# A change to a kernel

A Trainium2 kernel in raw Bass. Each change is traced through the code before it is run; then its result is given, and at the end why.

## The inputs

From the reference program:

~~~python
kernel_name = 'mk_macaron_d1_jaxref_r8_01b902'
~~~

The reference program's inputs, by name, type and shape:

~~~text
L0_attn_x: float32 [1, 1024, 256]
L0_attn_ln1_g: float32 [256]
L0_attn_ln1_b: float32 [256]
L0_attn_ln2_g: float32 [256]
L0_attn_ln2_b: float32 [256]
L0_attn_tm_g: float32 [256]
L0_attn_tm_b: float32 [256]
L0_attn_time_decay: float32 [256]
L0_attn_time_first: float32 [256]
L0_attn_Wk: float32 [256, 256]
L0_attn_Wv: float32 [256, 256]
L0_attn_Wr: float32 [256, 256]
L0_attn_Wo: float32 [256, 256]
L0_attn_bo: float32 [256]
L0_attn_cm_g: float32 [256]
L0_attn_cm_b: float32 [256]
L0_attn_Wck: float32 [256, 1024]
L0_attn_Wcv: float32 [1024, 256]
L0_attn_Wcr: float32 [256, 256]
L0_ffn_norm1_w: float32 [256]
L0_ffn_norm2_w: float32 [256]
L0_ffn_wq: float32 [256, 2048]
L0_ffn_wk: float32 [256, 512]
L0_ffn_wv: float32 [256, 512]
L0_ffn_wo: float32 [2048, 256]
L0_ffn_gate_w: float32 [256, 8]
L0_ffn_w1: float32 [8, 256, 512]
L0_ffn_w3: float32 [8, 256, 512]
L0_ffn_w2: float32 [8, 512, 256]
~~~

## The kernel

This version passes the check below. Parts that the changes do not touch are left out, as marked.

~~~python
from contextlib import ExitStack
import numpy as np
import concourse.bass as bass
from concourse import mybir
F32 = mybir.dt.float32
F32R = mybir.dt.float32r
BF16 = mybir.dt.bfloat16
F16 = mybir.dt.float16
I32 = mybir.dt.int32
U32 = mybir.dt.uint32
ALU = mybir.AluOpType
ACT = mybir.ActivationFunctionType
# ... lines 13 to 15 left out
NT, DC = T // P, D // P
HEADS, KVH, HD = 16, 4, 128
REP = HEADS // KVH
# ... lines 19 to 24 left out
HALF = 512
# ... lines 26 to 46 left out
def group_order(more, opening=False, carry=False):
    steps = {}
    def add(engine, step, us, place, *before):
        steps[step] = (engine, us, place + DUE.get(step[0], 0.0), [x for x in before if x in steps])
    blocks = [("kk", 1, DUE["q1"] - DUE["q1_each"])] if opening else []
    blocks += [("q1", k, DUE["q1"] + DUE["q1_each"] * k) for k in range(REP)]
    if more:
        blocks += [("q0", k, DUE["q0"] + DUE["q0_each"] * k) for k in range(REP)] + [("k", 0, 6.9), ("k", 1, 7.1)]
# ... lines 55 to 67 left out
    for i in range(NT + (EARLY if more else 0)):
        for hd in range(REP if i >= EARLY else 0):
            w = (i % NT + 1) * P
            add("PE", ("scores", i, hd), scores_us(w), i - 0.8 + 0.2 * hd, ("scores", i, hd - 1), ("scores", i - 1, REP - 1),
                ("turn", i - 2, i - 2), ("exp", i - 2, hd))
            add("DVE", ("max", i, hd), 0.08 + w / 990, i - 0.8 + 0.2 * hd, ("scores", i, hd), ("max", i, hd - 1),
                ("max", i - 1, REP - 1), ("attn_low", i - 4, 0))
            add("ACT", ("exp", i, hd), 0.24 + w / 1200, i - 0.8 + 0.2 * hd, ("max", i, hd), ("exp", i, hd - 1),
                ("exp", i - 1, REP - 1))
        if i >= NT:
            continue
        for j in range(i + 1):
# ... lines 80 to 82 left out
            bank, ring = m_of.get(m - 2, (-1, -1)), m_of.get(m - 3, (-1, -1))
            last = m_of.get(m - 1, (-1, -1))
            add("PE", ("turn", i, j), 0.44, at, ("exp", i, REP - 1), ("low", *bank), ("values", *ring), ("turn", *last))
# ... lines 86 to 90 left out
        if not more and i == NT - 1:
            for t in range(NT):
                at = NT - 1 + (t + 1) / NT
                add("PE", ("hT", t, 0), 0.22, at, ("added", t, 1), ("exp", NT - 1, REP - 1), ("hT", t - 1, 0), ("hT_out", t - 3, 0))
                add("ACT", ("hT_out", t, 0), 0.33, at, ("hT", t, 0), ("hT_out", t - 1, 0))
                add("PE", ("gate", t, 0), 0.25, at, ("hT_out", t, 0), ("gate", t - 1, 0))
    for n, (w, k, at) in enumerate(blocks):
        before = [(what, *blocks[n - 1][:2]) for what in ("project", "crossed", "straight", "rotated")] if n else [None] * 4
        two = [(what, *blocks[n - 2][:2]) for what in ("rotated",)] if n > 1 else [None]
        free = {"kk": None, "q1": None, "q0": ("scores", 3, REP - 1), "k": ("scores", NT - 1, REP - 1)}[w]
        add("PE", ("project", w, k), 1.39, at, before[0], free, ("w_split", 0, 0) if w in ("q0", "k") else None)
        add("ACT", ("crossed", w, k), 1.22, at, ("project", w, k), before[1], two[0])
        add("DVE", ("straight", w, k), 0.6, at, ("crossed", w, k), before[2])
        add("Pool", ("rotated", w, k), 5.34, at, ("crossed", w, k), ("straight", w, k), before[3])
        if (w, k) == ("q1", REP - 1) and more:
            add("Pool", ("w_split", 0, 0), 5.4, at + 0.1, ("project", w, k), ("rotated", w, k))
    if opening:
        for t in range(4, NT):
# ... lines 109 to 111 left out
            add("ACT", ("v_high", t, 0), 0.6, place, ("v", t, 0), ("v_high", t - 1, 0))
            add("DVE", ("v_low", t, 0), 0.69, place, ("v_high", t, 0), ("v_low", t - 1, 0))
            for i in range(t, NT):
                later.append((("values", i, t), ("v_low", t, 0)))
        later += [(("values", 1, 0), ("v_low", 6, 0)), (("scores", 4, 0), ("v_low", 5, 0))]
    for step in steps:
        if step[0] == "scores" and step[1] == 4:
            later.append((step, ("rotated", "q1", step[2])))
        if step[:2] == ("scores", NT):
            later += [(step, ("rotated", "q0", hd)) for hd in range(REP)] + [(step, ("rotated", "k", 0))]
    for step, before in later:
        steps[step][3].append(before)
    leaves = {"scores": ["exp"], "project": ["straight"], "v": ["v_low"]}
    free_at = dict.fromkeys(("PE", "ACT", "DVE", "Pool"), 0.0)
    done, orders, slots = {}, {e: [] for e in free_at}, []
    while len(done) < len(steps):
        best = None
        for step, (engine, us, at, before) in steps.items():
            if step in done or any(x not in done for x in before):
                continue
            start = max([free_at[engine]] + [done[x] + (HOP if steps[x][0] != engine else 0.07 * (engine != "PE")) for x in before])
            if step[0] in leaves and len(slots) >= 2:
                user = slots[-2]
                left = [(what, *user[1:]) for what in leaves[user[0]]]
                if any(x not in done for x in left):
                    continue
                start = max([start] + [done[x] + HOP for x in left])
            rank = (max(start, free_at[engine] + SLACK[engine]), at, start)
            if best is None or rank < best[0]:
                best = (rank, start, step)
        _, start, step = best
        engine, us, _, _ = steps[step]
        done[step] = free_at[engine] = start + us
        orders[engine].append(step)
        if step[0] in leaves:
            slots.append(step)
    return orders, max(done.values())
EARLY = 2
def scores_at(i):
    w = (i + 1) * P
    if w <= HALF:
        return 0, [(0, w)]
    if w - HALF > P:
        return 0, [(0, HALF), (HALF, w)]
    return HALF - w // 2, [(0, w // 2), (w // 2, w)]
DUE = {"q1": 0.52, "q1_each": 0.55, "q0": 12.79, "q0_each": -0.87, "scores": -0.1, "max": 3.51, "exp": -10.28,
       "turn": 0.18, "high": -18.47, "low": 9.71, "values": 14.03, "attn_high": 10.81, "attn_low": 8.77, "out": 2.86,
       "added": -8.89, "project": 0.44, "crossed": 3.72, "straight": -8.98, "rotated": -8.26}
SLACK = {"PE": 0.08, "ACT": 0.49, "DVE": 0, "Pool": 0.19}
def slot_users(order):
    found, n, last = {}, 0, [None, None]
    for step in order["PE"]:
        if step[0] in ("scores", "project") or step == ("v", NT - 1, 0):
            found[step] = (n % 2, last[n % 2])
            last[n % 2] = step
            n += 1
    return found, last
_first = [("k", 0)] + [("q0", k) for k in range(REP)]
V_BANK = [4, 5, 7, 6, 1, 3, 7]
# ... lines 171 to 201 stand in the diff
C_TOKEN = C_SLOT + NS * E
C_CHOICE = C_TOKEN + NT
C_SPARE = C_CHOICE + TOPK * NT
C_PLACE = C_SPARE + NS
C_LEFT = C_PLACE + P
C_TILE = C_LEFT + NT
C_ALL = C_TILE + 24
CHOICES = TOPK * NT
def constants():
    inv = (1.0 / THETA ** (np.arange(0, HD, 2, dtype=np.float32) / np.float32(HD))).astype(np.float32)
    ang = np.arange(T, dtype=np.float32)[None, :] * inv[:, None]
    cos, sin = np.cos(ang).astype(np.float32), np.sin(ang).astype(np.float32)
    rope = np.concatenate([np.concatenate([cos, cos]), np.concatenate([-sin, sin])], axis=1)
    ident = np.eye(P, dtype=np.float32)
    r = np.arange(P)
    mask = np.where(r[None, :] <= r[:, None], 0.0, -BIG).astype(np.float32)
    before = (r[:, None] < r[None, :]).astype(np.float32) / P
    small = np.zeros((P, C_ALL), np.float32)
    e = np.arange(E)
    small[:, C_KEY:C_KEY + E] = E - e
    small[:, C_THR:C_THR + E * E] = np.tile(np.where(e == 0, -1, e), E)
    small[:, C_BEFORE:C_BEFORE + E * E] = (e[None, :] < e[:, None]).ravel()
    small[:, C_SLOT:C_TOKEN] = np.repeat(np.arange(NS), E)
    small[:, C_TOKEN:C_CHOICE] = r[:, None] + P * np.arange(NT)
    small[:, C_CHOICE:C_SPARE] = 1 + r[:, None] + P * np.arange(CHOICES)
    small[:, C_SPARE:C_PLACE] = T + r[:, None]
    small[:, C_PLACE:C_LEFT] = -r[None, :] / P
    small[:, C_TILE:C_TILE + NS] = ROUND + np.arange(NS)
    small[:, C_LEFT:C_TILE] = T - 1 - r[:, None] - P * np.arange(NT)
    return {
        "c_rope": np.ascontiguousarray(rope, np.float32),
        "c_square": np.ascontiguousarray(np.concatenate([ident, mask, before], axis=1)),
        "c_small": small,
    }
def macaron(nc, a, out, scratch):
    rows_dram, sum_dram = scratch
    sums = [sum_dram, out.rearrange("a t d -> (a t) d")]
    with ExitStack() as ctx:
        def sb(name, shape, dt=F32, c=ctx):
            return c.enter_context(nc.sbuf_tensor(name, shape, dt))
        def sem(name):
            return ctx.enter_context(nc.semaphore(name))
        ps = ctx.enter_context(nc.psum_tensor("ps", [P, 8, 512], F32))
        h = sb("h", [P, NT, D])
        rope = sb("rope", [P, 2, T])
        with ExitStack() as phase:
            sb("x_place", [P, NT, D], c=phase)
            xs = sb("xs", [P, 2, D], c=phase)
            ys = sb("ys", [P, 2, D], c=phase)
            xsT = sb("xsT", [P, 2, 2, DC, P], F32R, c=phase)
            hid = sb("hid", [P, 2, F], c=phase)
            hidT = sb("hidT", [P, 2, F], c=phase)
        with ExitStack() as phase:
            sb("x_place_too", [P, 2 * NT, D], c=phase)
            cr_high = sb("cr_high", [P, DC, D], F32R, c=phase)
            u = sb("u", [P, D], c=phase)
            vmix = sb("vmix", [P, DC], c=phase)
            keep = sb("keep", [P, DC], c=phase)
            moment = sb("moment", [P, 4, NT, 2], c=phase)
# ... lines 261 to 272 left out
        square = sb("square", [P, 3, P])
        ident = square[:, 0, :]
        square16 = sb("square16", [P, 3, P], BF16)
        ones16 = sb("ones16", [P, P], BF16)
        ones16x4 = ones16[:].rearrange("p (o n) -> p o n", o=1).broadcast_to([P, 4, P])
# ... lines 278 to 294 left out
        with ExitStack() as phase:
# ... lines 296 to 299 left out
            straight = sb("straight", [P, 2, HALF], c=phase)
            crossed = sb("crossed", [P, 2, HALF], c=phase)
# ... lines 302 to 313 left out
        wv_in = straight
# ... lines 315 to 325 left out
            both = sb("both", [P, NT, E], BF16, c=phase)
# ... lines 327 to 355 left out
        with ExitStack() as phase:
# ... lines 357 to 367 left out
            kT_high = sb("kT_high", [P, IC, HALF], F32R, c=phase)
            kT_low = sb("kT_low", [P, IC, HALF], F32R, c=phase)
# ... lines 370 to 379 left out
        crossed4 = [crossed[:, 0, :], crossed[:, 1, :], probs[:, 0, 2, EARLY * P:EARLY * P + HALF],
                    probs[:, 0, 0, EARLY * P:EARLY * P + HALF]]
        straight4 = probs[:, 1, :, EARLY * P:EARLY * P + HALF]
        N1, N2, TMG, TMB, CMG, CMB, TF, TD = range(8)
        OUTER, FIRST_NORM, INNER, LAST_NORM = range(4)
        S = {}
        for name in (
            "square_in consts_in x_in x_read bd_ready onehot_ready ys_low x_sum x_ready stored scales_ready y_dve first_key rope_late x_in_last cols_in n1_in rope_in saved_late qkv_in wo_in saved base_in spare_in halved halves_in added ids_ready "
            "h_ready owner_ready dve_step consts_ready var_ready std_ready y_ready turned xT_ready "
            "w_split wo_split projected_qk v_done_ps wv_in wv_high wv_low cross_ready straight_ready rotated qk_ready v_high v_low "
            "sines_in qk_sum qk_high "
# ... lines 391 to 416 left out
        def softmax_n(gg, i, hd):
            if gg % KVH == 0 and i < EARLY:
                return gg * SOFT + (hd * EARLY + i if hd < REP else EARLY * REP)
# ... lines 420 to 422 left out
        class Group:
            def __init__(self, f, g, order):
# ... lines 425 to 427 left out
                self.qk0 = 10 * KVH * f + (0 if first else len(_first) + 10 * g + (1 if g else 0))
                self.qk = {}
                for step in order["PE"]:
                    if step[0] == "project":
                        self.qk[step[1:]] = len(self.qk)
            def slot(self, step):
                return self.users[step][0]
            def v_bank(self, t):
                return V_BANK[t] if t < len(V_BANK) else 2 * self.slot(("v", t, 0))
            def terms(self, block):
# ... lines 438 to 440 left out
                r = self.qk0 - len(_first) * (self.gg // KVH + 1) + n
                return straight[:, r % 2, :], crossed[:, r % 2, :]
# ... lines 443 to 446 left out
        def qk_place(what, k):
            if what in ("k", "kk"):
                return REP * HD, k, keysT[:, :, k * HALF:(k + 1) * HALF]
            half = int(what[1])
            return k * HD, half, queriesT[:, :, k, half * HALF:(half + 1) * HALF]
        block = ctx.enter_context(nc.Block())
        @block.sync
        def _(sp):
# ... lines 455 to 466 left out
            def attention_weights(f):
                def load(g, first=False):
# ... lines 469 to 471 left out
                    if first:
                        sp.dma_start(square[:], a["c_square"].rearrange("p (k n) -> p k n", k=3)).then_inc(S["square_in"], 16)
# ... lines 474 to 477 left out
                        sp.dma_start(rope[:, :, 0:HALF], rope_dram[:, :, 0:HALF]).then_inc(S["rope_in"], 16)
                    if g == 0:
                        sp.dma_start(wv_in[:], wv_d).then_inc(S["wv_in"], 16)
                    if first:
                        sp.dma_start(rope[:, :, HALF:], rope_dram[:, :, HALF:]).then_inc(S["rope_late"], 16)
# ... lines 483 to 553 left out
        def _(pool):
# ... lines 555 to 560 left out
            def group(f, g, order):
                grp = Group(f, g, order)
                for what, i, k in order["Pool"]:
# ... lines 564 to 569 left out
                    _, half, dst = qk_place(i, k)
                    n, (direct, across) = grp.qk_n((i, k)), grp.terms((i, k))
                    pool.wait_ge(S["cross_ready"], n + 1)
                    r = n - len(_first) * (f + 1)
                    pool.tensor_tensor(across, across, rope[:, 1, half * HALF:(half + 1) * HALF], ALU.mult
# ... lines 575 to 611 left out
            def attention(f):
# ... lines 613 to 617 left out
                pool.wait_ge(S["qk_ready"], 10 * KVH * f + len(_first))
                pool.wait_ge(S["h_ready"], NT * (f + 1))
                pool.wait_ge(S["consts_ready"], 1)
# ... lines 621 to 658 left out
        def _(act):
# ... lines 660 to 664 left out
            def group(f, g, order):
                grp = Group(f, g, order)
                gg = grp.gg
                for what, i, k in order["ACT"]:
                    if what == "crossed":
                        n, (_, across), s = grp.qk_n((i, k)), grp.terms((i, k)), grp.slot(("project", i, k))
                        scale = SCALE if i in ("k", "kk") else 1.0
                        act.wait_ge(S["projected_qk"], n + 1)
                        if order is FIRST and grp.qk[i, k] >= 4:
                            act.wait_ge(S["qk_sum"], len(_first) * f + grp.qk[i, k] - 3)
# ... lines 675 to 683 left out
                    if what == "qk_high":
                        (direct, _), (_, _, dst) = grp.terms((i, k)), qk_place(i, k)
                        act.wait_ge(S["qk_sum"], len(_first) * f + grp.qk[i, k] + 1)
                        act.activation(dst[:, 0], direct, ACT.Copy).then_inc(S["qk_high"], 1)
                    if what == "late_sqrt":
                        stream_sqrt(1)
                        act.activation(half[:, 1:2], half[:, 0:1], ACT.Exp)
                    if what == "late_y":
                        take_y(f, i)
                    if what == "late_high":
                        token_high(f, 1, i)
                    if what == "v_high":
                        act.wait_ge(S["v_done_ps"], NT * f + i + 1)
                        act.activation(values[:, 0, i, :], ps[:, grp.v_bank(i), :], ACT.Copy).then_inc(S["v_high"], 1)
                    if what == "exp":
                        n, w, slot_n = softmax_n(gg, i, k), (i % NT + 1) * P, grp.slot(("scores", i, k))
                        m, r = (i % 2) * REP + k, (i % 4) * REP + k
                        at, _ = scores_at(i % NT)
# ... lines 702 to 737 left out
            def token_high(f, half, c):
                act.wait_ge(S["n1_in"], 16)
                act.wait_ge(S["turned"], NT * f + 4 * half + 4)
                act.activation(tokT[:, 0, c, half * HALF:(half + 1) * HALF], ps[:, 2 * c + half, :], ACT.Copy,
# ... lines 742 to 877 left out
            def take(half):
                act.wait_ge(S["z_turned"], 1 + half)
                for c in range(DC):
                    act.activation(xT[:, c, 1 + half * HALF:1 + (half + 1) * HALF], ps[:, 4 + 2 * half + c, :], ACT.Identity,
                                   scale=cols[:, c, TMG:TMG + 1], bias=cols[:, c, TMB:TMB + 1]).then_inc(S["xT_taken"], 1)
            def mix_shifted(half):
                place = slice(half * HALF, (half + 1) * HALF)
# ... lines 885 to 890 left out
            def high(half):
                for c in range(DC):
                    place = slice(1 + half * HALF, 1 + (half + 1) * HALF)
# ... lines 894 to 971 left out
        def _(dve):
            steps = [0]
            def link(ins):
                steps[0] += 1
                ins.then_inc(S["dve_step"], 1)
                dve.wait_ge(S["dve_step"], steps[0])
            n_std = [0]
            late = [0]
            def stream_norms(half):
                n_std[0] += 1
                cols4 = slice(4 * half, 4 * half + 4)
                for t in range(4 * half, 4 * half + 4):
                    last = dve.bn_aggr(meanvar[:, t, :], stats[:, t, :])
                link(last)
                link(dve.tensor_scalar(var[:, 0, cols4], meanvar[:, cols4, 1], EPS, None, ALU.add))
                link(dve.reciprocal(std[:, 0, cols4], var[:, 0, cols4]))
                link(dve.tensor_tensor(var[:, 1, cols4], meanvar[:, cols4, 1], std[:, 0, cols4], ALU.mult))
                dve.tensor_scalar(var[:, 1, cols4], var[:, 1, cols4], EPS, None, ALU.add).then_inc(S["var_ready"], 1)
                return n_std[0]
            def scales(half, n):
                cols4 = slice(4 * half, 4 * half + 4)
                dve.wait_ge(S["std_ready"], n)
                link(dve.reciprocal(rstd[:, :, cols4], std[:, :, cols4]))
                link(dve.tensor_tensor(std[:, 0, cols4], rstd[:, 0, cols4], rstd[:, 1, cols4], ALU.mult))
                dve.scalar_tensor_tensor(out=std[:, 1, cols4], in0=meanvar[:, cols4, 0], scalar=-1.0, in1=std[:, 0, cols4],
                                         op0=ALU.mult, op1=ALU.mult).then_inc(S["scales_ready"], 1)
            def take_h(t):
                dve.tensor_scalar(h[:, t, :], x[:, t, :], meanvar[:, t, 0:1], rstd[:, 0, t:t + 1],
                                  ALU.subtract, ALU.mult).then_inc(S["h_ready"], 1)
            def token_low(f, half, c):
                place = slice(half * HALF, (half + 1) * HALF)
                dve.wait_ge(S["n1_in"], 16)
                dve.wait_ge(S["tokT_high"], 4 * f + 2 * half + c + 1)
                dve.scalar_tensor_tensor(
                    out=tokT[:, 1, c, place], in0=ps[:, 2 * c + half, :], scalar=cols[:, c, N1:N1 + 1],
                    in1=tokT[:, 0, c, place].bitcast(F32), op0=ALU.mult, op1=ALU.subtract).then_inc(S["xT_ready"], 2)
            def value_weights(f):
                dve.wait_ge(S["wv_high"], f + 1)
                dve.tensor_tensor(w_v[:, 1], wv_in[:], w_v[:, 0].bitcast(F32), ALU.subtract).then_inc(S["wv_low"], 1)
            dve.memset(ones[:], 1.0)
            dve.memset(causal[:, 0:T - P], 0.0)
            dve.memset(half[:], 0.5)
            link(dve.memset(ones16[:], 1.0 / P))
            def attention(f):
                if f == 0:
                    dve.wait_ge(S["x_in"], 16)
                    for t in range(NT // 2):
                        last = dve.bn_stats(stats[:, t, :], x[:, t, :])
                    link(last)
                    scales(0, stream_norms(0))
                    for t in range(Y_DVE):
                        dve.tensor_scalar(y[:, t, :], x[:, t, :], meanvar[:, t, 0:1], std[:, 0, t:t + 1],
                                          ALU.subtract, ALU.mult).then_inc(S["y_dve"], 1)
                    dve.wait_ge(S["first_key"], 1)
                    dve.tensor_tensor(w_qkv[:, 1, :, REP * HD:], w_in[:, :, REP * HD:], w_qkv[:, 0, :, REP * HD:].bitcast(F32),
                                      ALU.subtract).then_inc(S["first_key"], 1)
                    for t in range(NT // 2):
                        take_h(t)
                    for c in range(DC):
                        token_low(f, 0, c)
                    dve.wait_ge(S["x_in_last"], 16)
                    for t in range(NT // 2, NT):
# ... lines 1034 to 1046 stand in the diff
                    dve.wait_ge(S["consts_in"], 16 * 2)
                    dve.wait_ge(S["cols_in"], 16 * 7)
                    dve.tensor_copy(token_ids[:], small[:, C_TOKEN:C_CHOICE]).then_inc(S["ids_ready"], 1)
                    for c in range(DC):
                        dve.tensor_scalar(gate[:, c, :], gate[:, c, :], cols[:, c, N2:N2 + 1], None, ALU.mult
                                          ).then_inc(S["gate_ready"], 1)
                for g in range(1, KVH - 1):
                    group(f, g, ORDERS[True])
                group(f, KVH - 1, ORDERS[False])
                dve.wait_ge(S["out_added"], REP * NT * KVH * (f + 1))
            def group(f, g, order):
                grp = Group(f, g, order)
                gg = grp.gg
                for what, i, k in order["DVE"]:
                    if what == "straight":
                        n, (direct, _), s = grp.qk_n((i, k)), grp.terms((i, k)), grp.slot(("project", i, k))
                        _, half, _ = qk_place(i, k)
                        dve.wait_ge(S["cross_ready"], n + 1)
                        if order is FIRST and grp.qk[i, k] >= 4:
                            dve.wait_ge(S["qk_ready"], n - 3)
                        dve.scalar_tensor_tensor(out=direct, in0=ps[:, 2 * s, :],
                                                 scalar=SCALE if i in ("k", "kk") else 1.0,
                                                 in1=rope[:, 0, half * HALF:(half + 1) * HALF],
                                                 op0=ALU.mult, op1=ALU.mult).then_inc(S["straight_ready"], 1)
                    if what == "times_sines":
                        n, (_, across) = grp.qk_n((i, k)), grp.terms((i, k))
                        dve.tensor_tensor(across, across, rope[:, 1, 0:HALF], ALU.mult).then_inc(S["sines_in"], 1)
                    if what == "qk_sum":
                        n, (direct, across) = grp.qk_n((i, k)), grp.terms((i, k))
                        dve.wait_ge(S["sines_in"], len(_first) * f + grp.qk[i, k] + 1)
                        dve.wait_ge(S["straight_ready"], n + 1)
                        dve.tensor_tensor(direct, direct, across, ALU.add).then_inc(S["qk_sum"], 1)
                    if what == "qk_low":
                        n, (direct, _), (_, _, dst) = grp.qk_n((i, k)), grp.terms((i, k)), qk_place(i, k)
# ... lines 1081 to 1086 stand in the diff
                        take_h(i)
                    if what == "late_low":
                        token_low(f, 1, i)
                    if what == "v_low":
                        dve.wait_ge(S["v_high"], NT * f + i + 1)
                        dve.tensor_tensor(values[:, 1, i, :], ps[:, grp.v_bank(i), :], values[:, 0, i, :].bitcast(F32), ALU.subtract
                                          ).then_inc(S["v_low"], 1)
                    if what == "max":
                        s, w, m = 2 * grp.slot(("scores", i, k)), (i % NT + 1) * P, (i % 2) * REP + k
                        dve.wait_ge(S["scores_ready"], softmax_n(gg, i, k) + 1)
                        at, _ = scores_at(i % NT)
                        row = ps[:, s:s + 2, :].rearrange("p b n -> p (b n)")[:, at:at + w]
                        dve.tensor_tensor_reduce(out=row, in0=row, in1=causal[:, T - w:T], scale=-1.0, scalar=LARGEST,
                                                 op0=ALU.add, op1=ALU.min, accum_out=negmax[:, m:m + 1]
                                                 ).then_inc(S["max_ready"], 1)
                    if what == "low":
                        m = turns_before(i) + k
                        dve.wait_ge(S["probsT_high"], TURNS * gg + m + 1)
                        dve.tensor_tensor(probsT[:, m % 3, 1, :], ps[:, 4 + m % 2, :], probsT[:, m % 3, 0, :].bitcast(F32),
                                          ALU.subtract).then_inc(S["probsT_low"], 1)
                    if what == "attn_low":
                        m = (i % 4) * REP
                        dve.wait_ge(S["attnT_high"], NT * gg + i + 1)
                        dve.tensor_tensor(attnT[:, i % 2, 1, :], ps[:, 6 + i % 2, :], attnT[:, i % 2, 0, :].bitcast(F32),
                                          ALU.subtract).then_inc(S["attnT_low"], 1)
                        dve.reciprocal(rowinv[:, m:m + REP], rowsum[:, m:m + REP]).then_inc(S["rowinv_ready"], 1)
                    if what == "added":
                        m = (i % 4) * REP
                        dve.wait_ge(S["rowinv_ready"], NT * gg + i + 1)
                        dve.wait_ge(S["out_ps"], 2 * (NT * gg + i) + k + 1)
                        for hd in (2 * k, 2 * k + 1):
                            if hd:
                                dve.wait_ge(S["out_added"], REP * (NT * gg + i) + hd)
                            dve.scalar_tensor_tensor(out=h[:, i % NT, :], in0=ps[:, out_bank(i, k, order), (hd % 2) * D:(hd % 2 + 1) * D],
                                                     scalar=rowinv[:, m + hd:m + hd + 1], in1=h[:, i % NT, :],
                                                     op0=ALU.mult, op1=ALU.add).then_inc(S["out_added"], 1)
                        if k == 1 and order is ORDERS[False] and i >= 0:
                            dve.wait_ge(S["out_added"], REP * (NT * gg + i + 1))
                            dve.scalar_tensor_tensor(out=w_in[:, 0, 0:D], in0=h[:, i, :], scalar=1.0 / D, in1=h[:, i, :],
                                                     op0=ALU.mult, op1=ALU.mult, accum_out=var[:, 1, i:i + 1]
                                                     ).then_inc(S["squared"], 1)
            def route(f):
                bc = lambda ap: ap.rearrange("p (t o) -> p t o", o=1).broadcast_to([P, NT, E])
                keys = small[:, C_KEY:C_KEY + E].rearrange("p (o e) -> p o e", o=1).broadcast_to([P, NT, E])
                dve.wait_ge(S["logits_ps"], f + 1)
                logits = ps[:, 3, 0:NT * E].rearrange("p (t e) -> p t e", t=NT)
                for k in range(TOPK):
                    src = logits if k == 0 else work[:]
                    if k == 1:
                        n_std[0] += 1
                        dve.wait_ge(S["std_ready"], n_std[0])
                        dve.reciprocal(rstd[:, 0:1, :], std[:, 0:1, :]).then_inc(S["rstd_ready"], 1)
                        link(dve.scalar_tensor_tensor(out=work[:], in0=pick[:, 0], scalar=-BIG, in1=logits,
                                                      op0=ALU.mult, op1=ALU.add))
                    link(dve.tensor_reduce(top[:, k, :], src, AX.X, ALU.max))
                    link(dve.tensor_tensor(pick[:, k], src, bc(top[:, k, :]), ALU.is_equal))
                    link(dve.tensor_tensor(pick[:, k], pick[:, k], keys, ALU.mult))
                    link(dve.tensor_reduce(key[:], pick[:, k], AX.X, ALU.max))
                    link(dve.tensor_tensor(pick[:, k], pick[:, k], bc(key[:]), ALU.is_equal))
                dve.tensor_tensor(both[:], pick[:, 0], pick[:, 1], ALU.add).then_inc(S["pick_ready"], 1)
# ... lines 1147 to 1316 left out
            def mix(half):
                place, next_place = slice(half * HALF, (half + 1) * HALF), slice(1 + half * HALF, 1 + (half + 1) * HALF)
# ... lines 1319 to 1346 left out
            def low(half):
                place = slice(1 + half * HALF, 1 + (half + 1) * HALF)
# ... lines 1349 to 1374 left out
            def rwkv():
# ... lines 1376 to 1399 left out
                def gated(n, step):
                    dve.wait_ge(S["dve_step"], step)
# ... lines 1402 to 1430 left out
                for c in range(DC):
                    last = dve.tensor_tensor(Wvg[:, c, :], ps[:, c, 0:D], Wvg[:, c, :], ALU.mult)
                last.then_inc(S["z_sum"], 1)
                value_weight_low(1)
                edge_low()
                dve.wait_ge(S["vs_ps"], 1)
                dve.tensor_copy(vmix[:], ps[:, 2, 0:DC]).then_inc(S["vmix_ready"], 1)
                mix(1)
                dve.wait_ge(S["u_done"], 1)
                link(dve.tensor_tensor(u[:], ps[:, 3, 0:D], rows[:, 4, :], ALU.add))
                wide = u[:].rearrange("p (o d) -> p o d", o=1).broadcast_to([P, 2, D])
                g0 = gate(0)
                g1 = gate(1)
                gated(0, g0)
                gated(1, g1)
                dve.wait_ge(S["r_used"], 2)
                moments(INNER, h, range(0, 4))
                c0 = spread(INNER, 0)
                step = centred(INNER, h, 2, range(0, 4))
                g2 = gate(2)
                invert(INNER, 0, c0)
                dve.wait_ge(S["dve_step"], step)
                d0 = affine(INNER, 0, 3, 0)
                g3 = gate(3)
                invert(LAST_NORM, 0, d0)
                shift(LAST_NORM, 0)
                gated(2, g2)
                gated(3, g3)
                dve.wait_ge(S["r_used"], 4)
                moments(INNER, h, range(4, NT))
                c1 = spread(INNER, 1)
                low(0)
                step = centred(INNER, h, 2, range(4, NT))
                squares(0)
                invert(INNER, 1, c1)
                dve.wait_ge(S["dve_step"], step)
                d1 = affine(INNER, 0, 3, 1)
                add_h(0)
                add_h(1)
                invert(LAST_NORM, 1, d1)
                shift(LAST_NORM, 1)
                gated_value(0)
                gated_value(1)
                low(1)
                gated_value(2)
                add_h(2)
                add_h(3)
                link(gated_value(3))
                squares(1)
                first_half = stream_norms(0)
                dve.wait_ge(S["w_split"], 2 * KVH + 1)
                dve.tensor_tensor(w_qkv[:, 1], w_in[:], w_qkv[:, 0].bitcast(F32), ALU.subtract).then_inc(S["w_split"], 1)
                scales(0, first_half)
                gated_value(4)
                for t in range(NT // 2):
                    take_h(t)
                gated_value(5)
                for c in range(DC):
                    token_low(1, 0, c)
# ... lines 1490 to 1496 stand in the diff
            attention(1)
            moe(1)
        @block.tensor
        def _(pe):
# ... lines 1501 to 1506 stand in the diff
                else:
                    pe.wait_ge(S["y_ready"], NT * f + t + 1 - Y_DVE)
                for c in range(DC):
                    last = pe.transpose(ps[:, 2 * c + t // 4, (t % 4) * P:(t % 4 + 1) * P], y[:, t, c * P:(c + 1) * P], ident)
                last.then_inc(S["turned"], 1)
            def attention(f):
                if f == 0:
                    pe.wait_ge(S["dve_step"], 1)
                    spin(OPENING_SPINS[0])
                    pe.wait_ge(S["square_in"], 16)
                    for t in range(NT // 2):
                        turn_tokens(f, t)
                    spin(OPENING_SPINS[1])
                pe.wait_ge(S["xT_ready"], NT * f + 4)
                group(f, 0, FIRST)
                group(f, 0, SECOND)
                for g in range(1, KVH - 1):
                    group(f, g, ORDERS[True])
                group(f, KVH - 1, ORDERS[False])
            def products(dst, lhsT, rhs, start, stop):
                pe.matmul(dst, lhsT[0], rhs[0], start=start, stop=False)
                pe.matmul(dst, lhsT[1], rhs[0], start=False, stop=False)
                return pe.matmul(dst, lhsT[0], rhs[1], start=False, stop=stop)
            def parts(tensor, *index):
                index += (slice(None),) * (len(tensor.shape) - 2 - len(index))
                return [tensor[(slice(None), part) + index] for part in range(2)]
            def group(f, g, order):
                grp = Group(f, g, order)
                gg = grp.gg
                every = slice(None)
                for step in order["PE"]:
                    what, i, k = step
                    if step in grp.users:
                        (s, user), of = grp.users[step], grp
                        if user is None and order is not FIRST:
                            of = Group(f, 0, FIRST) if g == 0 else Group(f, g - 1, SECOND if g == 1 else ORDERS[True])
                            user = of.last[s]
                        if user is not None and user[0] == "scores":
                            pe.wait_ge(S["exp_done"], softmax_n(of.gg, user[1], user[2]) + 1)
                        elif user is not None and user[0] == "v":
# ... lines 1547 to 1552 stand in the diff
                        if i == 0:
                            pe.wait_ge(S["wv_low"], f + 1)
                            if f:
                                pe.wait_ge(S["cv_used"], NT)
                        if i == 4:
                            pe.wait_ge(S["xT_ready"], NT * (f + 1))
                        if i == 6:
                            pe.wait_ge(S["v_low"], NT * f + 3)
                        for c in range(DC):
                            last = products(ps[:, grp.v_bank(i), :], parts(tokT, c, slice(i * P, (i + 1) * P)), parts(w_v, c),
                                            c == 0, c == DC - 1)
                        last.then_inc(S["v_done_ps"], 1)
                    if what == "project":
                        if order is FIRST and i == "k" and f == 0:
                            pe.wait_ge(S["first_key"], 2)
                        else:
                            pe.wait_ge(S["w_split"], 2 * (gg + (1 if i in ("q1", "kk") or order is FIRST else 2)))
                        col, half, _ = qk_place(i, k)
                        for c in range(DC):
                            last = products(ps[:, 2 * s, :], parts(w_qkv, c, slice(col, col + HD)),
                                            parts(tokT, c, slice(half * HALF, (half + 1) * HALF)), c == 0, c == DC - 1)
                        last.then_inc(S["projected_qk"], 1)
                    if what == "scores":
                        if order is FIRST and i == 0:
                            pe.wait_ge(S["qk_ready"], 10 * gg + k + 2)
                        elif i % NT == 0 and k == 0 and order is not FIRST:
                            pe.wait_ge(S["qk_ready"], 10 * (gg + i // NT) + 5)
                        if i == 4:
                            pe.wait_ge(S["qk_ready"], 10 * gg + 6 + k + 1)
                            if g == 0:
                                pe.wait_ge(S["v_low"], NT * f + 6)
                        i %= NT
                        w = (i + 1) * P
                        q = parts(queriesT, k, slice(i * P, (i + 1) * P))
                        at, cuts = scores_at(i)
                        pair = ps[:, 2 * s:2 * s + 2, :].rearrange("p b n -> p (b n)")
                        for n, (lo, hi) in enumerate(cuts):
                            last = products(pair[:, at + lo:at + hi], q, parts(keysT, slice(lo, hi)), True, True)
                        last.then_inc(S["scores_ready"], 1)
                    if what == "turn":
                        m = turns_before(i) + k
                        if m < 2 and g == 0:
                            pe.wait_ge(S["v_low"], NT * f + m + 1)
                        if k == 0:
                            pe.wait_ge(S["exp_done"], softmax_n(gg, i, REP))
                        if m >= 2:
                            pe.wait_ge(S["probsT_low"], TURNS * gg + m - 1)
                        for hd in range(REP):
                            last = pe.transpose(ps[:, 4 + m % 2, hd * P:(hd + 1) * P],
                                                probs[:, i % 2, hd, k * P:(k + 1) * P], ident)
                        last.then_inc(S["turn_done"], 1)
                    if what == "values":
                        m = turns_before(i) + k
                        pe.wait_ge(S["probsT_low"], TURNS * gg + m + 1)
                        if g == 0 and k == i:
                            pe.wait_ge(S["v_low"], NT * f + (4, 7, 7, 7, 7, 7, 7, 8)[i])
                        if k == 0 and (g or i >= 2):
                            pe.wait_ge(S["out_added"], REP * (NT * gg + i - 1))
                        last = products(ps[:, 6 + i % 2, :], parts(values, k, slice(g * HD, (g + 1) * HD)), [probsT[:, m % 3, 0], probsT[:, m % 3, 1]],
                                        k == 0, k == i)
# ... lines 1613 to 1694 left out
            def moe(f):
                spin(SPINS[0])
                pe.wait_ge(S["pick_ready"], f + 1)
                pe.matmul(ps[:, 1, 0:NT * E], square16[:, 2, :], both[:].rearrange("p t e -> p (t e)"), start=True, stop=False)
                for s in range(1, NT):
                    pe.matmul(ps[:, 1, s * E:NT * E], ones16[:], both[:, 0:NT - s, :].rearrange("p t e -> p (t e)"),
                              start=False, stop=(s == NT - 1))
                for t in range(NT):
                    last = pe.matmul(ps[:, 1, 128:128 + E], ones16[:], both[:, t, :], start=(t == 0), stop=(t == NT - 1))
                last.then_inc(S["routing_ps"], 1)
                spin(SPINS[1])
# ... lines 1706 to 1710 left out
                spin(SPINS[2])
# ... lines 1712 to 1748 left out
            def turn_normed(n, t, bank):
                pe.wait_ge(S["z_ready"], n + 1)
                for c in range(DC):
                    last = pe.transpose(ps[:, bank + c, (t % 4) * P:(t % 4 + 1) * P], y[:, t, c * P:(c + 1) * P], ident)
# ... lines 1753 to 1775 left out
            def squares_in(th):
                for ic in range(IC):
# ... lines 1778 to 1782 left out
                    for c in range(DC):
                        place, key_of = slice(th * HALF, (th + 1) * HALF), slice(ic * P, (ic + 1) * P)
# ... lines 1785 to 1809 left out
            def rwkv():
# ... lines 1811 to 1814 left out
                spin(SPINS[3], 6)
# ... lines 1816 to 1836 left out
                spin(SPINS[4], 0)
# ... lines 1838 to 1840 left out
                spin(SPINS[5], 0)
# ... lines 1842 to 1883 left out
~~~

## The check

Each version is built for the chip and then run in the instruction-level simulator with its race detector on. The run must end, and the outputs must be finite and agree with the reference within bounds. A version can fail by a data race, a semaphore race, a deadlock, NaN or inf, wrong values, a read of memory that it has not written, or a refusal by the build. The simulator fills memory that was never written with NaN and refuses most reads of bytes that still belong to an earlier tile.

## Change 1, to the kernel above

~~~diff
--- before.py
+++ after.py
@@ -171,31 +171,32 @@
 def opening():
     pe, act, dve, pool = [], [], [], []
     blocks, early = len(_first), len(_first) + REP
+    late = range(NT // 2, NT)
+    def rotate(n):
+        return [(step, *_first[n]) for step in ("straight", "times_sines", "qk_sum")]
+    def lows(*which):
+        return [("qk_low", *_first[n]) for n in which]
     for n in range(blocks):
-        pe += [("project", *_first[n])]
-        pe += [("v", n - 1, 0)] if n in (1, 2) else []
-    pe += [("late_turn", t, 0) for t in range(NT // 2, NT)]
-    pe += [("v", 2, 0)]
-    for k in range(REP):
-        pe += [("scores", i, k) for i in range(EARLY)]
-        pe += [("v", 3 + k, 0)] if k < REP - 1 else []
-    for n in range(early):
-        act += [("crossed", *_first[n])] if n < blocks else []
-        act += [("late_sqrt", 0, 0)] if n == 0 else []
-        act += [("qk_high", *_first[n - 1])] if 0 <= n - 1 < blocks else []
-        act += [("late_y", t, 0) for t in (2 * n, 2 * n + 1)] if n in (2, 3) else []
-        act += [("late_high", c, 0) for c in range(DC)] if n == 4 else []
-        act += [("exp", i, n - 4) for i in range(EARLY) if 0 <= n - 4 < REP]
-        act += [("v_high", n - 5, 0)] if 0 <= n - 5 < 4 else []
-        dve += [("straight", *_first[n]), ("times_sines", *_first[n])] if n < blocks else []
-        dve += [("late_scales", 0, 0)] if n == 0 else []
-        dve += [("qk_sum", *_first[n])] if n < blocks else []
-        dve += [("qk_low", *_first[n - 1])] if 0 <= n - 1 < blocks else []
-        dve += [("late_low", c, 0) for c in range(DC)] if n == 4 else []
-        dve += [("late_h", NT // 2, 0)] if n == 4 else []
-        dve += [("max", i, n - 4) for i in range(EARLY) if 0 <= n - 4 < REP]
-        dve += [("v_low", n - 5, 0)] if 0 <= n - 5 < 4 else []
-        dve += [("late_h", t, 0) for t in range(NT // 2 + 1, NT)] if n == early - 2 else []
+        pe += [("project", *_first[n])] + ([("v", n - 1, 0)] if n in (1, 2) else [])
+    pe += [("spin", 6, 5), ("scores", 0, 0)] + [("late_turn", t, 0) for t in late] + [("v", 2, 0), ("scores", 1, 0), ("v", 3, 0)]
+    for k in range(1, REP):
+        pe += [("spin", 0, 5)] + [("scores", i, k) for i in range(EARLY)]
+    pe += [("v", 4, 0), ("v", 5, 0)]
+    for n in range(blocks):
+        act += [("crossed", *_first[n])]
+        act += [("qk_high", *_first[n - 1])] if 0 < n < blocks - 1 else []
+        act += [("late_sqrt", 0, 0)] if n == 2 else []
+        act += [("late_y", t, 0) for t in late] if n == 3 else []
+    act += [("qk_high", *_first[3]), ("exp", 0, 0), ("qk_high", *_first[4]), ("exp", 1, 0), ("v_high", 0, 0)]
+    act += [("exp", 0, 1), ("late_high", 0, 0), ("exp", 1, 1), ("v_high", 1, 0), ("late_high", 1, 0)]
+    act += [("exp", i, k) for k in range(2, REP) for i in range(EARLY)] + [("v_high", 2, 0), ("v_high", 3, 0)]
+    dve += rotate(0) + rotate(1) + lows(0) + [("late_norms", 0, 0)]
+    dve += rotate(2) + lows(1) + [("late_scales", 0, 0)]
+    dve += rotate(3) + lows(2) + [("late_h", NT // 2, 0), ("max", 0, 0)]
+    dve += rotate(4) + [("max", 1, 0)] + lows(3) + [("max", 0, 1), ("max", 1, 1)] + lows(4)
+    dve += [("v_low", 0, 0), ("max", 0, 2), ("late_low", 0, 0), ("max", 1, 2), ("v_low", 1, 0)]
+    dve += [("max", 0, 3), ("late_low", 1, 0), ("max", 1, 3), ("v_low", 2, 0), ("v_low", 3, 0)]
+    dve += [("late_h", t, 0) for t in late[1:]]
     return {"PE": pe, "ACT": act, "DVE": dve, "Pool": pool}
 FIRST = opening()
 C_KEY, C_THR, C_BEFORE, C_SLOT = 0, 8, 72, 136
@@ -1034,13 +1035,12 @@
                         last = dve.bn_stats(stats[:, t, :], x[:, t, :])
                     link(last)
                     value_weights(f)
-                    late[0] = stream_norms(1)
                     dve.wait_ge(S["square_in"], 16)
-                    dve.tensor_copy(square16[:], square[:]).then_inc(S["consts_ready"], 1)
                     link(dve.tensor_copy(causal[:, T - P:T], square[:, 1, :]))
                     dve.wait_ge(S["rope_in"], 16)
                 group(f, 0, FIRST)
                 if f == 0:
+                    dve.tensor_copy(square16[:], square[:]).then_inc(S["consts_ready"], 1)
                     dve.wait_ge(S["rope_late"], 16)
                 group(f, 0, SECOND)
                 if f == 0:
@@ -1081,6 +1081,8 @@
                         dve.wait_ge(S["qk_high"], len(_first) * f + grp.qk[i, k] + 1)
                         dve.tensor_tensor(dst[:, 1], direct, dst[:, 0].bitcast(F32), ALU.subtract
                                           ).then_inc(S["qk_ready"], 1)
+                    if what == "late_norms":
+                        late[0] = stream_norms(1)
                     if what == "late_scales":
                         scales(1, late[0])
                     if what == "late_h":
@@ -1490,7 +1492,6 @@
                 value_weights(1)
                 gated_value(6)
                 link(gated_value(7))
-                late[0] = stream_norms(1)
             attention(0)
             moe(0)
             rwkv()
@@ -1501,6 +1502,9 @@
             def spin(n, bank=4):
                 for _ in range(n):
                     pe.matmul(ps[:, bank, :], ones16[:], ones16x4, start=True, stop=True)
+            def spin_aside(bank, n):
+                for _ in range(n):
+                    pe.matmul(ps[:, bank, HALF // 2:], ones16[:], ones16x4[:, 0:2, :], start=True, stop=True)
             def turn_tokens(f, t):
                 if f == 0 and t < Y_DVE:
                     pe.wait_ge(S["y_dve"], t + 1)
@@ -1547,6 +1551,8 @@
                             pe.wait_ge(S["v_low"], NT * f + user[1] + 1)
                         elif user is not None:
                             pe.wait_ge(S["straight_ready"], of.qk_n(user[1:]) + 1)
+                    if what == "spin":
+                        spin_aside(i, k)
                     if what == "late_turn":
                         turn_tokens(f, i)
                     if what == "v":
~~~

### Trace

1. The hunks, in order:
   - `opening()`: new FIRST orders for PE, ACT and DVE. They add a `spin` step on bank 6 and three on bank 0, move `late_turn`, `v` 2, 4 and 5, `late_*` and `qk_low`, and add `late_norms`.
   - DVE `attention`: `stream_norms(1)` leaves the prologue, and the `square16` copy with `consts_ready` goes after FIRST.
   - DVE `group`: a `late_norms` handler.
   - `rwkv`: the trailing `stream_norms(1)` is removed.
   - PE: `spin_aside`, matmuls into `ps[:, bank, 256:512]`, and its call in `group`.

2. Slots in FIRST. `slot_users` counts projects and scores modulo 2. Projects 0 to 4 take slots 0,1,0,1,0. Then scores(0,k) takes slot 1 and scores(1,k) slot 0, for every k. A `spin` step is not a user. For i = 0 and 1, `scores_at` gives at = 0 and widths 128 and 256. Thus scores(0,k) uses bank 2 columns 0:128, and scores(1,k) uses bank 0 columns 0:256. The softmax numbers hd*2+i match the PE order (0,0),(1,0),(0,1),(1,1).

3. Does the new order deadlock at its first trips?
   - DVE does rotate(0), rotate(1), lows(0). `qk_low` 0 needs ACT's `qk_high` 0, which follows crossed(1). crossed(1) needs only project 1.
   - `late_norms` posts `var_ready`. ACT's `late_sqrt` follows crossed(2) and `qk_high` 1, both fed by DVE steps already done. project 2 needs `straight` 0.
   - `late_scales` waits on `std_ready` after lows(1), so the square root is reachable.
   - straight(4) waits `qk_ready` for n-3, met by lows(0). crossed(4) waits one `qk_sum`, met by rotate(0).
   
   No cycle shows here.

4. Middle and last trips.
   - scores(0,0) needs `qk_ready` 2 (lows(0), lows(1)) and straight(3). max(0,0) follows on DVE, after both.
   - ACT's exp(0,0) follows `qk_high` 3, which rotate(3) feeds. `qk_high` 4 needs rotate(4), which follows max(0,0) and not exp(0,0).
   - scores(0,1) needs `qk_ready` 3 and exp(0,0). scores(0,2) needs 4, and lows(3) precedes max(0,1). scores(0,3) needs 5, and lows(4) precedes max(0,2).
   - v 4 waits `xT_ready` NT*(f+1). That needs both `late_low` steps, which follow `late_high` and the turns PE issued earlier. Their DVE predecessors need at most scores(0,3), ahead of v 4 on PE.
   
   The orders close without a loop.

5. Norms moved into the group. At f = 0 the late `bn_stats` are linked before the group. At f = 1 the last `gated_value(7)` is linked before `attention(1)`. `late[0]` is set in `late_norms`, before `late_scales` reads it. `n_std` advances in the same sequence, half 0 then half 1. `scales(0, ...)` precedes them in both phases. The counts agree.

6. `consts_ready` moved. Pool waits for it in `attention` along with the five `qk_ready` and eight `h_ready`. FIRST's Pool list is empty, and DVE reaches the copy after FIRST without any Pool step behind that wait. The printed PE reader of `square16` is in `moe`, behind `pick_ready`, which DVE posts later. Other waits on this semaphore, if any, are in left-out lines. Nothing printed breaks.

7. `spin_aside` operands: `ones16` is bf16 [P,128], and `ones16x4[:, 0:2, :]` gives 256 columns. The output `ps[:, bank, 256:]` is 256 fp32 inside one bank. Shapes and the destination memory are legal. `ones16` is memset and linked at the start of DVE, and PE waited for `dve_step` 1.

8. Spin on bank 6: v 3 is the next printed FIRST writer of bank 6 and is on PE too. Its reader, `v_high` 3, runs after v 3. In FIRST no reader of bank 6 is open at the time of the spin, which comes before scores(0,0). For this place the suspicion closes within the printed group.

9. Spin on bank 0: is bank 0 free when it is written? PE issues scores(1,0) into bank 0, then v 3, then `("spin", 0, 5)`, then scores(0,1). The handler is just `if what == "spin": spin_aside(i, k)`. The step is not in `grp.users`, so the `exp_done` wait of the slot logic never applies. PE's wait for exp(1,0) comes only at scores(1,1), after the spin. Meanwhile DVE's max(1,0) reads and writes `row` in bank 0, released by `scores_ready` alone, and ACT's exp(1,0) follows on that slot. Nothing orders the spin with either.

10. Trip k = 2: PE runs scores(1,1), then at once five spin matmuls on bank 0. The `scores_ready` increment of scores(1,1) releases max(1,1). That step's only other obstacle is the DVE queue ahead of it, max(0,1), whose scores come earlier. PE streams at least 5 × 256 columns into bank 0, about half a microsecond even warm, while DVE may access columns 0:256 of the same bank on the same partitions. At k = 3 the pair is the spin after scores(1,2) against max(1,2) and exp(1,2).

11. Do disjoint columns save it? Bytes 1024:2048 of the bank are not the scores' bytes, so no value is overwritten, and the scores' accumulation is already over when `start=True` clears the bits. But the Trainium skill, on PSUM, says that accesses by two engines collide within one bank and 32-partition quadrant even at disjoint columns, that the hardware does not stall, and that guarding must be by bank rather than by address. All four quadrants are shared here: the spin writes 128 rows and the max reads 128 rows.

12. Could another wait order them indirectly? scores(0,2), which follows the k = 2 spin, waits for exp(0,1), and it too is after the spin. The last wait before the spin is scores(1,1)'s, on exp(1,0), a row earlier. For k = 1, v 3 adds time but no printed wait on max(1,0). The pair stays unordered.

13. Weighing: the order lists drain, semaphore counts hold, and values would be untouched by the column split. The fault met first is PE writing bank 0 in `spin_aside` while DVE and ACT still use the scores there, three times per FIRST group. The forecast is a PSUM bank conflict, reported as a data race. The remaining doubt is how strictly the checker treats disjoint columns.

Verdict before the run: it fails with a data race (chance of passing: 17 in 100).

### Result

The version failed with a data race.

~~~text
PsumBankConflict: PSUM bank conflict (core 0): DVE READ(ps) and the earlier PE WRITE(ps) both use PSUM bank 0, partitions 0-31, and nothing orders them: the earlier instruction is PE instruction #114 and engine DVE is only synchronized with PE instructions through #103.
Prior Instruction I-9502 :  PE Matmult out=[dt.float32@ps_set+256:[[4096, 128], [1, 256]]] in=[dt.bfloat16@ones16_set:[[128, 128], [0, 2], [1, 128]], dt.bfloat16@ones16_set:[[128, 128], [1, 128]]] start_tensor_calc=True stop_tensor_calc=True tile_size=(128, 128) tile_position=(0, 0) 
Current Instruction I-5065 : DVE TENSOR_TENSOR_REDUCE_ADD_MIN wait:S[scores_ready]>=2 out=[dt.float32@ps_set:[[4096, 128], [1, 256]], dt.float32@negmax_set+4:[[8, 128], [1, 1]]] in=[dt.float32@ps_set:[[4096, 128], [1, 256]], dt.bfloat16@causal_set+768:[[1024, 128], [1, 256]], 300000000000000000000000000000000000000, -1] isa_opcode=174 verify=True op_name=TENSOR_TENSOR_REDUCE_ADD_MIN rd1_en=True subdim=0 shape=CustomDveShape.TTSS imm2=0.0 row=1 perf_max=0 stateful=False 
~~~

## Trying a fix

Step 9 found it. PE #114 is the last `("spin", 0, 5)` matmul at k = 1; DVE's `scores_ready>=2`, `negmax+4` read is `max(1,0)`, synchronized only through #103, `scores(1,0)`. Six `v` 3 matmuls and five spins separate them. Spins need a bank without open readers.

~~~diff
--- before.py
+++ after.py
@@ -179,8 +179,8 @@
     for n in range(blocks):
         pe += [("project", *_first[n])] + ([("v", n - 1, 0)] if n in (1, 2) else [])
-    pe += [("spin", 6, 5), ("scores", 0, 0)] + [("late_turn", t, 0) for t in late] + [("v", 2, 0), ("scores", 1, 0), ("v", 3, 0)]
+    pe += [("spin", 6, 5), ("scores", 0, 0)] + [("late_turn", t, 0) for t in late] + [("v", 2, 0), ("scores", 1, 0)]
     for k in range(1, REP):
-        pe += [("spin", 0, 5)] + [("scores", i, k) for i in range(EARLY)]
-    pe += [("v", 4, 0), ("v", 5, 0)]
+        pe += [("spin", 6, 5)] + [("scores", i, k) for i in range(EARLY)]
+    pe += [("v", 3, 0), ("v", 4, 0), ("v", 5, 0)]
     for n in range(blocks):
         act += [("crossed", *_first[n])]
~~~

Bank 6 has no reader in FIRST until `v_high` 3, so all four spins can use it once `v` 3 follows the last scores. The order 0 to 5 of the `v` steps keeps `v_done_ps` exact, and `v_high` 3 and `v_low` 3 already stand behind every exp and max, so no wait cycle appears. `values` 0 still waits for `v_low` 4. Left-out bank 6 users before the second attention, or a fault hidden behind this one, remain the risk. Chance of passing: 77 in 100.

The patched version passed the check.

The run confirms that four spins on bank 6, with `v` 3 after the last scores, pass the check; the patched version was not run on a chip. The patch cures the fault at all three trips of the loop. It gives up `v` 3 as PE work between scores(1,0) and scores(0,1). The count of six `v` 3 matmuls rests on `DC`, whose `D` is left out; 103 + 6 + 5 = 114 agrees with it.

## Why change 1 failed

The rule that decides the case is in the skill's PSUM page: two engines must be kept apart by bank and quadrant, not by address, so unused columns of a live bank give no cover. Before the change, FIRST's PE writers of bank 0 were projects and scores, which are in `grp.users` and, from the slot's second use in the group on, wait for the slot's last reader.

On a chip the run could go wrong too, where the accesses overlap in time: the skill page reports PSUM_COLLISION at disjoint columns too, with colliding reads mostly wrong and colliding writes mostly dropped (this kernel not run on a chip).

The trace in hindsight. The forecast was right. Step 9 decided it, with the very pair reported, and step 11 gave the bank rule.

Step 13 is false for a chip in "values would be untouched by the column split": the same measurements saw the collision at disjoint columns too, and found colliding reads mostly wrong and colliding ScalarE and VectorE writes mostly dropped. The trips at k = 2 and k = 3 are the same gap; the run stopped at the first one, and the patched version moves all three spins.

The result settles step 13's doubt about disjoint columns: the checker objects. Step 5 rested on left-out lines for who writes `stats` before the moved norms at f = 1; step 8 for bank 6's earlier readers at f = 1; step 9 for the exp body.

To carry over. When warm-up matmuls are added to a PSUM bank that holds live results, check that each access of another engine to that bank, in the quadrants they write, is ordered before or after them; writing to unused columns of that bank is no protection.
